# A change to a kernel

A Trainium2 kernel in raw Bass. Each change is traced through the code before it is run; then its result is given, and at the end why.

## The inputs

From the reference program:

~~~python
kernel_name = 'mk_gps_d1_gnn_r8_85a073'
~~~

The reference program's inputs, by name, type and shape:

~~~text
x: float32 [1250, 1024]
src: int32 [41250]
dst: int32 [41250]
L0_gnn_W: float32 [1024, 1024]
L0_gnn_b: float32 [1024]
L0_mix_Wq: float32 [1024, 1024]
L0_mix_bq: float32 [1024]
L0_mix_Wk: float32 [1024, 1024]
L0_mix_bk: float32 [1024]
L0_mix_Wv: float32 [1024, 1024]
L0_mix_bv: float32 [1024]
L0_mix_Wo: float32 [1024, 1024]
L0_mix_bo: float32 [1024]
L0_ffn_w1_w: float32 [512, 1024]
L0_ffn_w1_s: float32 [512]
L0_ffn_w2_w: float32 [512, 1024]
L0_ffn_w2_s: float32 [512]
L0_ffn_h1_w: float32 [512, 512]
L0_ffn_h1_s: float32 [512]
L0_ffn_h2_w: float32 [512, 512]
L0_ffn_h2_s: float32 [512]
L0_ffn_w3_w: float32 [1024, 512]
L0_ffn_w3_s: float32 [1024]
~~~

## The kernel

This version passes the check below. Parts that the changes do not touch are left out, as marked.

~~~python
from contextlib import ExitStack
import concourse.bass as bass
from concourse import mybir
F32 = mybir.dt.float32
F32R = mybir.dt.float32r
BF16 = mybir.dt.bfloat16
F16 = mybir.dt.float16
I32 = mybir.dt.int32
U16 = mybir.dt.uint16
I16 = mybir.dt.int16
ALU = mybir.AluOpType
ACT = mybir.ActivationFunctionType
AX = mybir.AxisListType
RMAX = bass.bass_isa.ReduceOp.max
P = 128
N = 1250
D = 1024
HID = 512
E = 41250
NT = -(-N // P)
KD = D // P
KH = HID // P
HALF = 512
NCH = -(-E // P)
ROWL = 328
STATIC_CHUNKS = 4
CAPACITY = STATIC_CHUNKS * P
LAST_FIRST = P * ROWL - CAPACITY
EXTRA_CHUNKS = 2
EX_COL = 64
PAIRS = STATIC_CHUNKS // 2
OH_BUFS = 5
KEY_BUFS = 4
WIN = 13
WCOLS = WIN * NT
WPT = -(-P // WIN)
NWIN = NT * WPT
ROW_COLS = ROWL + 2
THR_COL, FIRST_COL, FLAG_COL = 332, 340, 448
CHUNKS = [(0, 418), (418, 416), (834, 416)]
RING = 10
PHI_BUFS = 3
STAGE_A = 10
STAGE_B = 4
HI_ACT = 64
LO_POOL = 10
LO_DVE = 40
SECOND = 64
BY_HAND = (*range(66, 72), *range(74, 80))
LO_FIRST = (3, 5, 7)
WO_BUFS = 4
PH_BUFS = 3
XR_BUFS = 3
EXACT_COUNT = 4096
LN_EPS = 1e-5
DEN_EPS = 1e-6
NEVER = 2000
KV0, Q0, G0, M0, A0, B0, C0, D0, E0 = 0, 32, 48, 64, 72, 80, 88, 92, 96
NSLICE = 104
MIX_ORDER = [4, 5, 6, 7, 8, 9, 3, 2, 1, 0]
EARLY = [(f, o, 369) for o in (512, 881) for f in range(KD)]
LATE = [(f, o, 256) for o in (256, 0) for f in range(KD)]
PIECES = EARLY + LATE
LATE_BUFS = 4
def pieces_of(t):
    return range(2 * t, 2 * t + 2) if t < len(EARLY) // 2 else range(0)
def pieces_before(t):
    return len(EARLY) + (0 if t >= 4 else KD if t >= 2 else 2 * KD)
def tile_of(i):
    return i if i < NT else MIX_ORDER[i - NT]
GATED = [(f, c) for c in (2, 1, 0) for f in range(2)] + [(2 + f, c) for c in range(3) for f in range(2)]
def rows(t):
    return min(P, N - t * P)
# ... lines 74 to 91 left out
UNIT = units()
NBANK = 3
SLAB_END = {KV0 + KD * s + KD - 1: UNIT["kv", s, NT - 1] for s in range(4)}
# ... lines 95 to 98 left out
def windows_of(step):
    if 10 <= step < 35:
        return list(range(4 * (step - 10), 4 * (step - 9)))
    return []
def sums_of(step):
    return step + 1 + (step + 1) // NT
def width(w):
    return min(WIN, P - w % WPT * WIN)
def tile_ended(step):
    return [w // WPT for w in windows_of(step) if w % WPT == WPT - 1]
def build(nc, x, src_rows, dst_rows, wslices, wo, bkv, bq, gb, bo, scales, w3s, out):
    with ExitStack() as ctx:
        def sb(name, shape, dt, where=ctx):
            return where.enter_context(nc.sbuf_tensor(name, shape, dt))
        def sem(name):
            return ctx.enter_context(nc.semaphore(name))
        PS = ctx.enter_context(nc.psum_tensor("PS", [P, 8, 512], F32))
# ... lines 116 to 131 left out
        more_i = sb("more_i", [P, 1], I32)
        bounds = sb("bounds", [P, NWIN], I32)
        with ExitStack() as r1:
            stage_x = sb("stage_x", [P, STAGE_A - STAGE_B, 512], F32, r1)
        wo_sb = sb("wo_sb", [P, WO_BUFS, 512], F32)
        ph_in = sb("ph_in", [P, PH_BUFS, 418], F32)
        with ExitStack() as r2:
# ... lines 139 to 141 left out
            kraw = sb("kraw", [P, KEY_BUFS, WPT, STATIC_CHUNKS, 2], F32, r2)
            key_off = sb("key_off", [P, NWIN, 2], I16, r2)
            ex_src = sb("ex_src", [P, EXTRA_CHUNKS, P], BF16, r2)
            ex_dst = sb("ex_dst", [P, EXTRA_CHUNKS, WCOLS], BF16, r2)
# ... lines 146 to 165 left out
        with ExitStack() as r3:
# ... lines 167 to 172 left out
            below = sb("below", [P, ROWL], F32, r3)
            row_of = sb("row_of", [P, NWIN + 1], F32, r3)
            thr = sb("thr", [P, NWIN + 1], F32, r3)
            thr_g = sb("thr_g", [P, 1], F32, r3)
            first_d = sb("first_d", [P, 1], F32, r3)
            unsorted = sb("unsorted", [P, 1], F32, r3)
            start_g = sb("start_g", [P, 1], F32, r3)
            starts = sb("starts", [P, NWIN + 1], F32, r3)
            sizes = sb("sizes", [P, NWIN + 2], F32, r3)
            iota_i = sb("iota_i", [P, WCOLS], I32, r3)
            kvb = sb("kvb", [P, 2, 512], F32, r3)
# ... lines 184 to 201 left out
        phin_d = nc.dram_tensor("phin_d", [KD, P, N], F32, kind="Internal").ap()
        keys_d = nc.dram_tensor("keys_d", [P * ROWL, 2], F32, kind="Internal").ap()
        ct_d = nc.dram_tensor("ct_d", [NT, P, NT * P], U16, kind="Internal").ap()
        x1_d = nc.dram_tensor("x1_d", [N, D], F32, kind="Internal").ap()
        x2_d = nc.dram_tensor("x2_d", [N, D], F32, kind="Internal").ap()
# ... lines 207 to 293 left out
        def bank(i):
            return i % NBANK
        def wait_read(eng, i):
            eng.wait_ge(acc_free[bank(i)], i // NBANK + 1)
        def wait_full(eng, i):
            eng.wait_ge(acc_full, i + 1)
        def slice_ready(k):
            return k + 1 if k < M0 else k + 1 - KD
        def wait_released(eng, k):
            if k in (A0 - RING, A0 - RING + 1):
                wait_full(eng, UNIT["agg", 1, NT - 1])
            elif k in SLAB_END:
                wait_full(eng, SLAB_END[k])
            else:
                eng.wait_ge(w_used, k + 1 - sum(e < k for e in SLAB_END))
        def slot(k):
            return k % RING if k < M0 else (k - KD) % RING
        def hs1(hl, t):
            if t < NT - 2:
                k, o = 4 * (t % 2), t // 2 * P
                return act_t[0:rows(t), hl, k:k + 4, o:o + P]
            return ring[0:rows(t), 4 + t - (NT - 2), hl, :].rearrange("p (a b) -> p a b", a=4)
        def piece_in(i):
            n = PIECES[i][2]
            if i < len(EARLY):
                return ph_in[:, i % PH_BUFS, 0:n]
            j = (i - len(EARLY)) % LATE_BUFS
            return ph_in[:].rearrange("p a b -> p (a b)")[:, n * j:n * j + n]
        def as_rows(ap, half):
            return ap.rearrange("p (a b) -> p a b", a=4) if half else ap
        def h_rows(half, hl, t):
            return hs1(hl, t) if half else hs[0:rows(t), hl, t, :]
        slices = list(range(M0)) + list(range(A0, NSLICE))
        def stage_slot(n):
            return n % STAGE_A if n < SECOND else (n - SECOND) % STAGE_A
        stage_uses = [[n for n in range(len(slices)) if stage_slot(n) == i] for i in range(STAGE_A)]
        def stage_buf(n):
            i = stage_slot(n)
            return stage[:, i, :] if i < STAGE_B else stage_x[:, i - STAGE_B, :]
        def loads_freed_by(n):
            uses = stage_uses[stage_slot(n)]
            i = uses.index(n) + 1
            return [m for m in uses[i:i + 1] if not n < SECOND <= m or stage_slot(m) < STAGE_B]
        def weight_hi(eng, copy, n):
            k = slices[n]
            i = stage_slot(n)
            eng.wait_ge(stage_in[i], 16 * (stage_uses[i].index(n) + 1))
            if k >= RING:
                wait_released(eng, k - RING)
            copy(ring[:, slot(k), 0, :], stage_buf(n)).then_inc(w_hi, 1)
        def weight_lo(eng, n):
            k = slices[n]
            eng.wait_ge(w_hi, n + 1)
            if n:
                eng.wait_ge(w_ready, n)
            eng.tensor_tensor(ring[:, slot(k), 1, :], stage_buf(n),
                              ring[:, slot(k), 0, :].bitcast(F32), ALU.subtract).then_inc(w_ready, 1)
        def xrows(d, t):
            return d[t * P:t * P + rows(t), :]
        block = ctx.enter_context(nc.Block())
        @block.sync
        def _(sp):
# ... lines 356 to 370 left out
            def kvb_load(s):
                sp.wait_ge(s_done, (NT + 1) * (s - 1))
                sp.dma_start(kvb[:, s % 2, :], bkv[s:s + 1, :].to_broadcast([P, 512])).then_inc(kvb_in[s % 2], 16)
            def phin_store(f):
                sp.wait_ge(phin_ready, 3 * (f + 1))
                sp.dma_start(phin_d[f], phiq[:, f % PHI_BUFS, :]).then_inc(phin_stored[f % PHI_BUFS], 16)
            def keys_load(dt):
                if dt == 0:
                    sp.wait_ge(bounds_ready, 1)
                    sp.wait_ge(keys_stored, 16)
                if dt >= KEY_BUFS:
                    sp.wait_ge(kcur_ready, dt - KEY_BUFS + 1)
                for j in range(WPT):
                    w = WPT * dt + j
                    first = sp.value_load(bounds[0:1, w:w + 1], min_val=0, max_val=LAST_FIRST)
                    sp.dma_start(kraw[:, dt % KEY_BUFS, j],
                                 keys_d[bass.ds(first, CAPACITY), :].rearrange("(p c) k -> p c k", p=P)).then_inc(keys_got[dt], 16)
            for dt in range(KEY_BUFS):
                keys_load(dt)
            for step in range(64):
                if step in (NT + 1, 2 * NT + 1):
                    kvb_load(step // NT + 1)
                for dt in (tile_ended(step - 1) if step >= 1 else []):
                    sp.wait_ge(ct_ready, dt + 1)
                    sp.dma_start(ct_d[dt], ctile[:, dt % 2].rearrange("p a b -> p (a b)")).then_inc(ct_stored[dt % 2], 16)
# ... lines 396 to 404 left out
            def xh_load(i):
                t, half = divmod(i, 2)
                if i >= 2:
                    sp.wait_ge(x1_stored[half], 16 * t)
                sp.dma_start(xh[0:rows(t), half, :],
                             x[t * P:t * P + rows(t), half * 512:half * 512 + 512]).then_inc(xh_in[half], 16)
            def wo_load(i):
                half, p = divmod(i, KD)
                if i >= WO_BUFS:
                    wait_full(sp, UNIT["m", (i - WO_BUFS) // KD, (i - WO_BUFS) % KD])
                sp.dma_start(wo_sb[:, i % WO_BUFS, :], wo[p, :, half * 512:half * 512 + 512]).then_inc(wo_in[i % WO_BUFS], 16)
            def ph_load(i):
                f, o, n = PIECES[i]
                j = i - len(EARLY)
                if j >= LATE_BUFS:
                    sp.wait_ge(ph_lo, i - LATE_BUFS + 1)
                elif j >= 0:
                    sp.wait_ge(ph_lo, len(EARLY))
                elif i >= PH_BUFS:
                    sp.wait_ge(ph_lo, i - PH_BUFS + 1)
                sp.dma_start(piece_in(i), phin_d[f, :, o:o + n]).then_inc(
                    ph_late[j % LATE_BUFS] if j >= 0 else ph_loaded[i % PH_BUFS], 16)
            def xr_load(j):
                t, b = MIX_ORDER[j], j % XR_BUFS
                if j >= XR_BUFS:
                    sp.wait_ge(x2_stored[b], 16 * (j // XR_BUFS))
                    sp.wait_ge(xn_ready, NT + j - XR_BUFS + 1)
                sp.dma_start(xr[0:rows(t), b, :], xrows(x1_d, t)).then_inc(xr_in[b], 16)
# ... lines 433 to 481 left out
            def y_load(t):
                if t >= XR_BUFS:
                    sp.wait_ge(y_stored[t % XR_BUFS], 16 * (t // XR_BUFS))
                sp.dma_start(xr[0:rows(t), t % XR_BUFS, :], xrows(x2_d, t)).then_inc(y_in[t % XR_BUFS], 16)
# ... lines 486 to 504 left out
        def _(pool):
            chain = [0]
            def link(ins):
                chain[0] += 1
                ins.then_inc(pool_chain, 1)
                pool.wait_ge(pool_chain, chain[0])
            def load(n):
                pool.dma_start(stage_buf(n), wslices[n]).then_inc(stage_in[stage_slot(n)], 16)
# ... lines 513 to 517 left out
            def weights(n):
                if n >= HI_ACT and n not in BY_HAND:
                    weight_hi(pool, nc.gpsimd.tensor_copy, n)
                if n < LO_POOL and n not in LO_FIRST or LO_DVE <= n and n not in BY_HAND:
                    weight_lo(nc.gpsimd, n)
                if n >= KD:
                    reload(n)
            def reload(n):
                for m in loads_freed_by(n):
                    pool.wait_ge(w_ready, n + 1)
                    load(m)
# ... lines 529 to 533 left out
            nc.gpsimd.iota(iota_i[:], [[1, WCOLS]], base=0, channel_multiplier=0).then_inc(consts, 1)
            nc.gpsimd.iota(thr[:, 0:NWIN].rearrange("p (a b) -> p a b", a=NT), [[P, NT], [WIN, WPT]], base=0, channel_multiplier=0,
                           allow_small_or_imprecise_dtypes=True).then_inc(consts, 1)
            nc.gpsimd.iota(d_row[:, ROWL + 1:ROWL + 2], [[0, 1]], base=0, channel_multiplier=ROWL,
                           allow_small_or_imprecise_dtypes=True).then_inc(consts, 1)
            nc.gpsimd.memset(thr[:, NWIN:], float(NT * P)).then_inc(consts, 1)
            for n in range(KD):
                reload(n)
# ... lines 542 to 545 left out
            def slab_rest(first):
                for n in range(first, first + 6):
                    weight_lo(nc.gpsimd, n)
                for n in range(first, first + 8):
                    if n >= first + 6:
                        weights(n)
                    else:
                        reload(n)
            slab_rest(42)
            slab_rest(50)
            def ctu_load(t):
                if t >= 2:
                    pool.wait_ge(clo_ready, t - 1)
                pool.dma_start(ctu[:, t % 2].rearrange("p a b -> p (a b)"), ct_d[t]).then_inc(ctu_in[t % 2], 16)
            for b in range(PHI_BUFS):
                pool.wait_ge(phin_stored[b], 16 * len(range(b, KD, PHI_BUFS)))
            for b in range(2):
                pool.wait_ge(ct_stored[b], 16 * NT // 2)
            for t in range(2):
                ctu_load(t)
            for n in range(HI_ACT - 6, HI_ACT):
                weight_lo(nc.gpsimd, n)
            for n in range(HI_ACT - 6, HI_ACT):
                reload(n)
            for t in range(2, NT):
                ctu_load(t)
            pool.wait_ge(ph_lo, len(PIECES))
            wait_full(pool, UNIT["m", 1, KD - 1])
            for n in range(HI_ACT, HI_ACT + 2):
                weights(n)
            for n in range(SECOND + STAGE_B, SECOND + STAGE_A):
                load(n)
            for n in range(HI_ACT + 2, len(slices)):
                weights(n)
        @block.scalar
        def _(act):
            def ln_root(i):
                act.wait_ge(var_ready, i + 1)
                nc.scalar.activation(ln[0:rows(tile_of(i)), i % 2, 1:2], ln[0:rows(tile_of(i)), i % 2, 0:1],
                                     ACT.Sqrt).then_inc(std_ready, 1)
            def ln_apply(i):
                t = tile_of(i)
                r = rows(t)
                act.wait_ge(rstd_ready, i + 1)
                if i >= 2:
                    act.wait_ge(tr_done, 2 * (i - 1))
                if i < NT:
                    to, of = xn[0:r, i % 2, :], xrow[0:r, i % 2, :]
                else:
                    to, of = xn2[0:r, i % 2, :], xr[0:r, (i - NT) % XR_BUFS, :]
                nc.scalar.activation(to, of, ACT.Identity, bias=ln[0:r, i % 2, 5:6],
                                     scale=ln[0:r, i % 2, 4:5]).then_inc(xn_ready, 1)
            def transposed_hi(i):
                t = tile_of(i)
                for g in range(2):
                    act.wait_ge(tr_done, 2 * i + g + 1)
                    nc.scalar.activation(
                        act_t[:, 0, 4 * g:4 * g + 4, t * P:t * P + rows(t)],
                        PS[:, 5 + g, :].rearrange("p (a b) -> p a b", a=4)[:, :, 0:rows(t)],
                        ACT.Copy).then_inc(tr_hi, 1)
            def adj_out(w):
                dt, j = divmod(w, WPT)
                act.wait_ge(adj_done, w + 1)
                if j == 0 and dt >= 2:
                    act.wait_ge(ct_stored[dt % 2], 16 * (dt // 2))
                    act.wait_ge(csum_ready, dt - 1)
                n = width(w)
                nc.scalar.activation(
                    ctile[:, dt % 2, :, j * WIN:j * WIN + n],
                    PS[:, 5 + w % 2, 0:n * NT].rearrange("p (a b) -> p b a", a=n),
                    ACT.Copy).then_inc(cnt_ready, 1)
            def hi(n):
                weight_hi(act, lambda o, i: nc.scalar.activation(o, i, ACT.Copy), n)
            ln_root(0)
            hi(0)
            hi(1)
            ln_apply(0)
            hi(2)
            hi(3)
            transposed_hi(0)
            ln_root(1)
            hi(4)
            hi(5)
            ln_apply(1)
            for n in range(6, 10):
                hi(n)
            for step in range(40):
                r = rows(step % NT)
                if step < 9:
                    transposed_hi(step + 1)
                if step == 0:
                    ln_root(2)
                if step < 8:
                    ln_apply(step + 2)
                if step % NT == NT - 1:
                    for n in range(step // NT * KD + 10, step // NT * KD + 16):
                        hi(n)
                counted = windows_of(step - 1) if step else []
                for w in counted[:1]:
                    adj_out(w)
                act.wait_ge(kmin_ready, step + 1)
                nc.scalar.activation(kexp[0:r, step % 2, :], kmin[0:r, step % 2, :], ACT.Exp).then_inc(kexp_ready, 1)
                u = UNIT["kv", step // NT, step % NT]
                if step >= 2:
                    act.wait_ge(s_done, sums_of(step - 2))
                nc.scalar.activation(vt[0:r, step % 2, :], PS[0:r, bank(u), 256:512],
                                     ACT.Copy).then_inc(acc_free[bank(u)], 1)
                if step < 7:
                    ln_root(step + 3)
                for w in counted[1:]:
                    adj_out(w)
                if step % NT == NT - 1:
                    for n in range(step // NT * KD + 16, step // NT * KD + 18):
                        hi(n)
            act.wait_ge(consts, 3)
            s_ps = PS[:, 3:5, :].rearrange("p a (b c) -> p (a b) c", c=P)
            def sums_out():
                act.wait_ge(s_done, sums_of(39))
                for g in range(2):
                    o = slice(64 * g, 64 * g + 64)
                    nc.scalar.activation(st_blk[o, :, o], s_ps[o, :, o], ACT.Copy).then_inc(st_ready, 1)
                for i in range(2):
                    u = UNIT["z", i]
                    wait_full(act, u)
                    act.wait_ge(z_cleared, 1)
                    z_ps = PS[:, bank(u), :].rearrange("p (a b) -> p a b", a=4)
                    nc.scalar.activation(zblk[0:64, 4 * i:4 * i + 4, 0:64], z_ps[0:64, :, 0:64], ACT.Copy)
                    nc.scalar.activation(zblk[64:P, 4 * i:4 * i + 4, 64:P], z_ps[64:P, :, 64:P],
                                         ACT.Copy).then_inc(acc_free[bank(u)], 1)
            def den_copy(i):
                n = CHUNKS[i % 3][1]
                act.wait_ge(den_done, i + 1)
                if i >= 2:
                    act.wait_ge(phin_ready, i - 1)
                nc.scalar.activation(rec[:, i % 2, 0:n], PS[:, 3 + i % 2, 0:n], ACT.Identity,
                                     bias=eps_sb).then_inc(den_read, 1)
            act.wait_ge(small_in, 32)
            for i in range(24):
                f, c = divmod(i, 3)
                n = CHUNKS[c][1]
                u = UNIT["q", f, c]
                if i % 12 == 11:
                    for k in range(42 + 8 * (i // 12), 48 + 8 * (i // 12)):
                        hi(k)
                act.wait_ge(qmin_ready, i + 1)
                nc.scalar.activation(qmin[:, i % 2, 0:n], qmin[:, i % 2, 0:n], ACT.Exp).then_inc(qact_ready, 1)
                if i >= 2:
                    act.wait_ge(phiq_ready, i - 1)
                nc.scalar.activation(qrel[:, i % 2, 0:n], PS[:, bank(u), 0:n], ACT.Relu,
                                     bias=bq_sb[:, f:f + 1]).then_inc(acc_free[bank(u)], 1)
                if i == 0:
                    sums_out()
                if i >= 2:
                    den_copy(i - 2)
                if i % 12 == 11:
                    for k in range(48 + 8 * (i // 12), 50 + 8 * (i // 12)):
                        hi(k)
            def h_out(half, t):
                u = UNIT["h", half, t]
                wait_full(act, u)
                nc.scalar.activation(h_rows(half, 0, t), as_rows(PS[0:rows(t), bank(u), :], half), ACT.Copy,
                                     scale=dinv[0:rows(t), t:t + 1]).then_inc(hs_hi, 1)
            def cf_out(t):
                act.wait_ge(ctu_in[t % 2], 16 * (t // 2 + 1))
                if t >= 2:
                    wait_full(act, UNIT["agg", 1, t - 2])
                nc.scalar.activation(cf[:, t % 2], ctu[:, t % 2], ACT.Copy).then_inc(cf_ready, 1)
            act.wait_ge(deg_copied, 1)
            nc.scalar.activation(deg[:, 1, :], deg[:, 0, :], ACT.Sqrt).then_inc(root_deg, 1)
            act.wait_ge(dinv_ready, 1)
            for b in range(2):
                act.wait_ge(ct_stored[b], 16 * NT // 2)
            for t in range(NT):
                if t == NT - 1:
                    for n in range(58, HI_ACT):
                        hi(n)
                h_out(0, t)
                if t < 2:
                    den_copy(22 + t)
            for t in range(NT):
                h_out(1, t)
                if t in (4, 6):
                    cf_out((t - 4) // 2)
            def m_out(half, p):
                u = UNIT["m", half, p]
                wait_full(act, u)
                to = m1[:, 0, p, :] if half else ring[:, slot(M0 + p), 0, :]
                nc.scalar.activation(to, PS[:, bank(u), :], ACT.Copy).then_inc(m_hi, 1)
            wait_full(act, UNIT["h", 1, NT - 1])
            for p in range(KD):
                m_out(0, p)
            def ph_split(i):
                f, o, n = PIECES[i]
                j = i - len(EARLY)
                if j >= 0:
                    act.wait_ge(ph_late[j % LATE_BUFS], 16 * (j // LATE_BUFS + 1))
                else:
                    act.wait_ge(ph_loaded[i % PH_BUFS], 16 * (i // PH_BUFS + 1))
                nc.scalar.activation(act_t[:, 0, f, o:o + n], piece_in(i), ACT.Copy).then_inc(ph_hi, 1)
# ... lines 745 to 790 left out
                        act.wait_ge(hid_lo, 12)
                    if j >= 2:
                        act.wait_ge(g_lo, j - 1)
                    nc.scalar.activation(hb[:, i % 2, 0:n], PS[:, bank(u), 0:n], ACT.Gelu,
                                         scale=scl[:, 2 + g, f:f + 1]).then_inc(acc_free[bank(u)], 1)
                    wait_read(act, u)
                    to = hid_t if g else act_t
                    nc.scalar.activation(to[:, 0, f, o:o + n], hb[:, i % 2, 0:n], ACT.Copy).then_inc(g_hi, 1)
        @block.vector
        def _(dve):
            chain = [0]
            def link(ins):
                chain[0] += 1
                ins.then_inc(dve_chain, 1)
                dve.wait_ge(dve_chain, chain[0])
            def ln_stats(i):
                t = tile_of(i)
                r = rows(t)
                src = xrow[0:r, i % 2, :] if i < NT else xr[0:r, (i - NT) % XR_BUFS, :]
                for g in range(2):
                    link(dve.bn_stats(stats[0:r, i % 2, 6 * g:6 * g + 6], src[:, 512 * g:512 * g + 512]))
                link(dve.bn_aggr(mv[0:r, i % 2, :], stats[0:r, i % 2, :]))
                dve.tensor_scalar(ln[0:r, i % 2, 0:1], mv[0:r, i % 2, 1:2], LN_EPS, None,
                                  ALU.add).then_inc(var_ready, 1)
            def newton(v, root, y, tmp, tmp2, last):
                link(dve.reciprocal(y, root))
                link(dve.tensor_tensor(tmp, y, y, ALU.mult))
                link(dve.tensor_tensor(tmp2, tmp, v, ALU.mult))
                link(dve.tensor_scalar(tmp, tmp2, -0.5, 1.5, ALU.mult, ALU.add))
                return dve.tensor_tensor(last, y, tmp, ALU.mult)
            def ln_finish(i):
                r = rows(tile_of(i))
                v, root, y, t3, out, shift = [ln[0:r, i % 2, j:j + 1] for j in range(6)]
                dve.wait_ge(std_ready, i + 1)
                dve.wait_ge(var_ready, i + 1)
                link(dve.reciprocal(y, root))
                link(dve.tensor_scalar(t3, y, y, v, ALU.mult, ALU.mult))
                link(dve.tensor_scalar(t3, t3, -0.5, 1.5, ALU.mult, ALU.add))
                link(dve.tensor_scalar(out, y, t3, None, ALU.mult))
                dve.tensor_scalar(shift, mv[0:r, i % 2, 0:1], out, -1.0, ALU.mult, ALU.mult).then_inc(rstd_ready, 1)
            def transposed_lo(i):
                t = tile_of(i)
                for g in range(2):
                    dve.wait_ge(tr_hi, 2 * i + g + 1)
                    o = slice(t * P, t * P + rows(t))
                    dve.tensor_tensor(act_t[:, 1, 4 * g:4 * g + 4, o],
                                      PS[:, 5 + g, :].rearrange("p (a b) -> p a b", a=4)[:, :, 0:rows(t)],
                                      act_t[:, 0, 4 * g:4 * g + 4, o].bitcast(F32), ALU.subtract).then_inc(tr_lo, 1)
            def edge_keys():
                dve.wait_ge(edges_in, 32)
                dve.wait_ge(consts, 7)
                link(dve.tensor_scalar(e_hi[:], e_src[:], 7, None, ALU.logical_shift_right))
                link(dve.tensor_scalar(e_src[:], e_src[:], P - 1, None, ALU.bitwise_and))
                link(dve.tensor_copy(keys[:, 0:ROWL, 0], e_src[:]))
                dve.scalar_tensor_tensor(keys[:, 0:ROWL, 1], e_dst[:, 0:ROWL], float(NT), e_hi[:], ALU.mult, ALU.add).then_inc(keys_ready, 1)
                dve.wait_ge(keys_ready, 1)
            def edge_constants():
                link(dve.memset(key_off[:, :, 0], 0.0))
                link(dve.tensor_scalar(key_off[:, :, 1], thr[:, 0:NWIN], float(-NT), None, ALU.mult))
                link(dve.tensor_copy(iota_c[:], iota_i[:]))
                for j in range(2):
                    link(dve.tensor_copy(iota_2[:, :, j], iota_i[:]))
                link(dve.tensor_copy(ident_u[:], ident[:]))
            def edge_rows():
                link(dve.tensor_copy(d_row[:, 0:ROWL + 1], e_dst[:]))
                link(dve.tensor_copy(first_d[:], d_row[:, 0:1]))
                link(dve.memset(first_d[0:1], -1.0))
                link(dve.tensor_scalar(row_of[:], thr[:], first_d[:], None, ALU.is_gt))
                dve.scalar_tensor_tensor(row_of[:], thr[:], d_row[:, ROWL:ROWL + 1], row_of[:], ALU.is_le,
                                         ALU.mult).then_inc(rows_known, 1)
            def edge_order():
                link(dve.tensor_tensor(below[:], d_row[:, 0:ROWL], d_row[:, 1:ROWL + 1], ALU.is_gt))
                link(dve.tensor_reduce(unsorted[:], below[:], AX.X, ALU.max))
            def edge_starts():
                a = slice(0, NWIN + 1)
                dve.wait_ge(rows_got, 1)
                link(dve.tensor_copy(thr_g[a], PS[a, 7, THR_COL:THR_COL + 1]))
                link(dve.tensor_scalar(below[a], PS[a, 7, 0:ROWL], thr_g[a], None, ALU.is_lt))
                link(dve.tensor_reduce(start_g[a], below[a], AX.X, ALU.add))
                dve.tensor_tensor(start_g[a], start_g[a], PS[a, 7, ROWL + 1:ROWL + 2], ALU.add).then_inc(starts_known, 1)
            def edge_bounds():
                dve.wait_ge(starts_got, 1)
                link(dve.tensor_copy(starts[0:1], PS[0:1, 7, FIRST_COL:FIRST_COL + NWIN + 1]))
                link(dve.tensor_copy(sizes[0:1, NWIN:NWIN + 1], PS[0:1, 7, FLAG_COL:FLAG_COL + 1]))
                link(dve.tensor_tensor(sizes[0:1, 0:NWIN], starts[0:1, 1:NWIN + 1], starts[0:1, 0:NWIN], ALU.subtract))
                link(dve.tensor_scalar(sizes[0:1, 0:NWIN], sizes[0:1, 0:NWIN], float(CAPACITY), None, ALU.is_gt))
                link(dve.tensor_reduce(sizes[0:1, NWIN + 1:NWIN + 2], sizes[0:1, 0:NWIN + 1], AX.X, ALU.max))
                link(dve.tensor_scalar(more_i[0:1], sizes[0:1, NWIN + 1:NWIN + 2], 1.0, None, ALU.min))
                dve.tensor_scalar(bounds[0:1], starts[0:1, 0:NWIN], 0.0, float(LAST_FIRST), ALU.max,
                                  ALU.min).then_inc(bounds_ready, 1)
            trips = dve.alloc_register("extra_trips")
            dve.reg_mov(trips, 0)
            clears = dve.alloc_register("cleared_groups")
            dve.reg_mov(clears, 0)
            def group_keys(dt):
                dve.wait_ge(keys_got[dt], 16 * WPT)
                dve.tensor_tensor(kcur[:, dt % 2], kraw[:, dt % KEY_BUFS].rearrange("p w c k -> p w k c"),
                                  key_off[:, WPT * dt:WPT * (dt + 1), :].unsqueeze(3).to_broadcast([P, WPT, 2, STATIC_CHUNKS]),
                                  ALU.add).then_inc(kcur_ready, 1)
                dve.wait_ge(kcur_ready, dt + 1)
            def window(w):
                dt, j = divmod(w, WPT)
                b = w % OH_BUFS
                if w >= OH_BUFS:
                    dve.wait_ge(adj_done, w - OH_BUFS + 1)
                if j == 0:
                    group_keys(dt)
                def pairs(k, n):
                    return k.rearrange("p (a b) -> p a b", b=2).unsqueeze(2).to_broadcast([P, PAIRS, n, 2])
                def count(n):
                    return iota_2[:, 0:n, :].unsqueeze(1).to_broadcast([P, PAIRS, n, 2])
                dve.tensor_tensor(oh_src[:, b], count(P), pairs(kcur[:, dt % 2, j, 0], P), ALU.is_equal)
                dve.tensor_tensor(oh_dst[:, b], count(WCOLS), pairs(kcur[:, dt % 2, j, 1], WCOLS),
                                  ALU.is_equal).then_inc(onehot, 1)
            def all_counts(dt, more):
                with dve.If(more > 0):
                    for j in range(WPT):
                        w = WPT * dt + j
                        n = width(w)
                        to = ctile[:, dt % 2, :, j * WIN:j * WIN + n]
                        dve.reg_add(clears, clears, 1)
                        dve.memset(to, 0.0).then_inc(ex_cleared, 1)
                        with dve.Fori(0, ROWL, EXTRA_CHUNKS) as c:
                            for k in range(EXTRA_CHUNKS):
                                at = bass.ds(c + k, 1)
                                dve.tensor_scalar(ex_src[:, k, :], iota_c[:, 0:P], keys[:, at, 0], None, ALU.is_equal)
                                ins = dve.tensor_scalar(ex_dst[:, k, :], iota_c[:], keys[:, at, 1],
                                                        float(-NT * (P * dt + WIN * j)), ALU.subtract, ALU.is_equal)
                            ins.then_inc(ex_ready, 1)
                            dve.reg_add(trips, trips, 1)
                            cleared, used = dve.snap(clears), dve.snap(trips)
                            dve.wait_ge(ex_cleared, cleared)
                            dve.wait_ge(ex_used, used)
                            dve.tensor_tensor(to, to, PS[:, 7, EX_COL:EX_COL + n * NT].rearrange("p (a b) -> p b a", a=n),
                                              ALU.add).then_inc(ex_added, 1)
                            dve.wait_ge(ex_added, dve.snap(trips))
            def count_tile(dt, more):
                dve.wait_ge(cnt_ready, WPT * (dt + 1))
                all_counts(dt, more)
                c = ctile[:, dt % 2, dt, :]
                dve.tensor_tensor(c, c, ident_u[:], ALU.add).then_inc(ct_ready, 1)
                dve.wait_ge(ct_ready, dt + 1)
                if dt >= 2:
                    dve.wait_ge(deg_done, dt - 1)
                link(dve.tensor_tensor(cadd[:, 0:5], ctile[:, dt % 2, 0:5], ctile[:, dt % 2, 5:10], ALU.add))
                link(dve.tensor_tensor(cadd[:, 5:7], cadd[:, 0:2], cadd[:, 2:4], ALU.add))
                link(dve.tensor_tensor(cadd[:, 7], cadd[:, 5], cadd[:, 6], ALU.add))
                dve.tensor_tensor(csum[:, dt % 2, :], cadd[:, 7], cadd[:, 4], ALU.add).then_inc(csum_ready, 1)
                dve.wait_ge(csum_ready, dt + 1)
                link(dve.tensor_reduce(cmx[:, dt:dt + 1], csum[:, dt % 2, :], AX.X, ALU.max))
            dve.wait_ge(x_in[0], 16)
            ln_stats(0)
            ln_finish(0)
            dve.wait_ge(x_in[1], 16)
            ln_stats(1)
            transposed_lo(0)
            weight_lo(dve, LO_FIRST[0])
            ln_finish(1)
            for n in LO_FIRST[1:]:
                weight_lo(dve, n)
            dve.wait_ge(x_in[0], 32)
            ln_stats(2)
            edge_parts = {1: edge_keys, 2: edge_constants, 3: edge_rows, 4: edge_order, 5: edge_starts, 7: edge_bounds}
            dve_more = None
            for step in range(40):
                s, t = divmod(step, NT)
                r = rows(t)
                b = step % 2
                if step < 9:
                    transposed_lo(step + 1)
                if step == 0:
# ... lines 962 to 967 left out
                link(dve.tensor_tensor(kb[0:r, b, :], PS[0:r, bank(u), 0:256], kvb[0:r, s % 2, 0:256], ALU.add))
                dve.tensor_scalar(kmin[0:r, b, :], kb[0:r, b, :], 0.0, None, ALU.min).then_inc(kmin_ready, 1)
                if step < 7:
                    dve.wait_ge(x_in[(step + 3) % 2], 16 * ((step + 3) // 2 + 1))
# ... lines 972 to 997 left out
                if t == NT - 1:
                    for n in range(8 * s + 16, 8 * s + 18):
                        if n < LO_DVE:
                            weight_lo(dve, n)
                for dt in (tile_ended(step - 1) if step >= 1 else []):
                    count_tile(dt, dve_more)
                if step == 38:
# ... lines 1005 to 1009 left out
            def q_min(i):
                f, c = divmod(i, 3)
                n = CHUNKS[c][1]
                u = UNIT["q", f, c]
                wait_full(dve, u)
                dve.tensor_scalar(qmin[:, i % 2, 0:n], PS[:, bank(u), 0:n], bq_sb[:, f:f + 1], 0.0,
                                  ALU.add, ALU.min).then_inc(qmin_ready, 1)
            def q_add(i):
                f, c = divmod(i, 3)
                o, n = CHUNKS[c]
                dve.wait_ge(qact_ready, i + 1)
                wait_read(dve, UNIT["q", f, c])
                if f >= PHI_BUFS and c == 0:
                    dve.wait_ge(phin_stored[f % PHI_BUFS], 16 * (f // PHI_BUFS))
                dve.tensor_tensor(phiq[:, f % PHI_BUFS, o:o + n], qmin[:, i % 2, 0:n], qrel[:, i % 2, 0:n],
                                  ALU.add).then_inc(phiq_ready, 1)
            def den_invert(i):
                n = CHUNKS[i % 3][1]
                dve.wait_ge(den_read, i + 1)
                dve.reciprocal(rec[:, i % 2, 0:n], rec[:, i % 2, 0:n]).then_inc(rec_ready, 1)
            def den_apply(i):
                f, c = divmod(i, 3)
                o, n = CHUNKS[c]
                dve.wait_ge(rec_ready, i + 1)
                dve.wait_ge(phiq_ready, i + 1)
                dve.tensor_tensor(phiq[:, f % PHI_BUFS, o:o + n], phiq[:, f % PHI_BUFS, o:o + n], rec[:, i % 2, 0:n],
                                  ALU.mult).then_inc(phin_ready, 1)
# ... lines 1037 to 1054 left out
            def h_lo(half, t):
                r = rows(t)
                u = UNIT["h", half, t]
                dve.wait_ge(hs_hi, NT * half + t + 1)
                dve.scalar_tensor_tensor(h_rows(half, 1, t), as_rows(PS[0:r, bank(u), :], half), dinv[0:r, t:t + 1],
                                         h_rows(half, 0, t).bitcast(F32), ALU.mult, ALU.subtract).then_inc(acc_free[bank(u)], 1)
            def c_lo(t):
                dve.wait_ge(cf_ready, t + 1)
                if t >= 1:
                    wait_full(dve, UNIT["agg", 1, t - 1])
                dve.tensor_tensor(clo[:], ctu[:, t % 2], cf[:, t % 2].bitcast(F32), ALU.subtract).then_inc(clo_ready, 1)
# ... lines 1066 to 1087 left out
            def m_lo(half, p):
                u = UNIT["m", half, p]
                dve.wait_ge(m_hi, KD * half + p + 1)
                if half:
                    to, hi = m1[:, 1, p, :], m1[:, 0, p, :]
                else:
                    to, hi = ring[:, slot(M0 + p), 1, :], ring[:, slot(M0 + p), 0, :]
                dve.tensor_tensor(to, PS[:, bank(u), :], hi.bitcast(F32), ALU.subtract).then_inc(acc_free[bank(u)], 1)
            for p in range(KD):
                m_lo(0, p)
            def ph_rest(i):
                f, o, n = PIECES[i]
                dve.wait_ge(ph_hi, i + 1)
                dve.tensor_tensor(act_t[:, 1, f, o:o + n], piece_in(i),
                                  act_t[:, 0, f, o:o + n].bitcast(F32), ALU.subtract).then_inc(ph_lo, 1)
# ... lines 1103 to 1109 left out
            def mix_bias(j):
                r, b = rows(MIX_ORDER[j]), j % XR_BUFS
                dve.wait_ge(bo_in, 16)
                dve.wait_ge(xr_in[b], 16 * (j // XR_BUFS + 1))
                link(dve.tensor_tensor(xr[0:r, b, :], xr[0:r, b, :], bo_sb[0:r, :], ALU.add))
            def mix_out(half, j):
                t = MIX_ORDER[j]
                r = rows(t)
                u = UNIT["mix", half, t]
                wait_full(dve, u)
                dve.wait_ge(xr_in[j % XR_BUFS], 16 * (j // XR_BUFS + 1))
                a = xr[0:r, j % XR_BUFS, 512 * half:512 * half + 512]
                dve.tensor_tensor(a, PS[0:r, bank(u), :], a, ALU.add).then_inc(acc_free[bank(u)], 1)
# ... lines 1123 to 1183 left out
                    o = slice(512 * h, 512 * h + 512)
                    dve.tensor_tensor(xn2[0:r, h, 0:512], PS[0:r, bank(u), :], w3s_sb[0:r, o], ALU.mult).then_inc(acc_free[bank(u)], 1)
                    wait_read(dve, u)
                    dve.tensor_tensor(xr[0:r, t % XR_BUFS, o], xr[0:r, t % XR_BUFS, o], xn2[0:r, h, 0:512],
                                      ALU.add).then_inc(y_ready, 1)
        @block.tensor
        def _(pe):
            def open_unit(u):
                if u >= NBANK:
                    pe.wait_ge(acc_free[bank(u)], u // NBANK)
                return bank(u)
            def transpose_tile(i):
                t = tile_of(i)
                r = rows(t)
                src = xn if i < NT else xn2
                pe.wait_ge(xn_ready, i + 1)
                if i >= 1:
                    pe.wait_ge(tr_lo, 2 * i)
                for g in range(2):
                    for j in range(4):
                        e = 4 * g + j
                        ins = pe.transpose(PS[:, 5 + g, j * P:j * P + r], src[0:r, i % 2, e * P:(e + 1) * P],
                                           ident[0:r, 0:r])
                    ins.then_inc(tr_done, 1)
            def node_rows(hl, k, t):
                return act_t[:, hl, k, t * P:t * P + rows(t)]
            def gemm_rows(u, t, k0, first, last, fresh=False):
                b = open_unit(u)
                out_ap = PS[0:rows(t), b, :]
                for k in range(KD):
                    if fresh and k % 4 == 0:
                        pe.wait_ge(tr_lo, 2 * t + 1 + k // 4)
                    if fresh and t == 0 and k == 4:
                        transpose_tile(1)
                    if first:
                        pe.wait_ge(w_ready, slice_ready(k0 + k))
                    pe.matmul(out_ap, node_rows(0, k, t), ring[:, slot(k0 + k), 0, :], start=(k == 0), stop=False)
                    pe.matmul(out_ap, node_rows(1, k, t), ring[:, slot(k0 + k), 0, :], start=False, stop=False)
                    ins = pe.matmul(out_ap, node_rows(0, k, t), ring[:, slot(k0 + k), 1, :], start=False, stop=(k == KD - 1))
                    if last and k < KD - 1:
                        ins.then_inc(w_used, 1)
                ins.then_inc(acc_full, 1)
            def kv_sum(step):
                s, t = divmod(step, NT)
                r = rows(t)
                pe.wait_ge(phik_ready, step + 1)
                wait_read(pe, UNIT["kv", s, t])
                for p in range(2):
                    o = 256 * (s % 2) + P * p
                    ins = pe.matmul(PS[:, 3 + s // 2, o:o + P], vt[0:r, step % 2, P * p:P * (p + 1)],
                                    phik[0:r, step % 2, P * p:P * (p + 1)], start=(t == 0 and p == 0),
                                    stop=False, skip_group_check=True)
                ins.then_inc(s_done, 1)
                if t == NT - 1:
                    pe.wait_ge(ksum_ready, step + 1)
                    pe.wait_ge(kvb_in[s % 2], 16 * (s // 2 + 1))
                    for p in range(2):
                        o = 256 * (s % 2) + P * p
                        ins = pe.matmul(PS[:, 3 + s // 2, o:o + P], kvb[:, s % 2, 256 + P * p:256 + P * (p + 1)],
                                        ksum[:, 256 * s + P * p:256 * s + P * (p + 1)], start=False,
                                        stop=True, skip_group_check=True)
                    ins.then_inc(s_done, 1)
            trips = pe.alloc_register("extra_trips_pe")
            pe.reg_mov(trips, 0)
            def window(w):
                b = 5 + w % 2
                o = w % OH_BUFS
                pe.wait_ge(onehot, w + 1)
                if w >= 2:
                    pe.wait_ge(cnt_ready, w - 1)
                for j in range(STATIC_CHUNKS):
                    n = width(w) * NT
                    ins = pe.matmul(PS[:, b, 0:n], oh_src[:, o, j // 2, :, j % 2], oh_dst[:, o, j // 2, 0:n, j % 2],
                                    start=(j == 0), stop=(j == STATIC_CHUNKS - 1))
                ins.then_inc(adj_done, 1)
            def all_counts(more):
                with pe.If(more > 0):
                    for j in range(WPT):
                        with pe.Fori(0, ROWL, EXTRA_CHUNKS):
                            pe.reg_add(trips, trips, 1)
                            pe.wait_ge(ex_ready, pe.snap(trips))
                            for k in range(EXTRA_CHUNKS):
                                ins = pe.matmul(PS[:, 7, EX_COL:EX_COL + WCOLS], ex_src[:, k, :], ex_dst[:, k, :],
                                                start=(k == 0), stop=(k == EXTRA_CHUNKS - 1))
                            ins.then_inc(ex_used, 1)
            def degree(dt, more):
                all_counts(more)
                pe.wait_ge(csum_ready, dt + 1)
                pe.matmul(PS[0:rows(dt), 7, dt:dt + 1], csum[:, dt % 2, 0:rows(dt)], ones[:, 0:1],
                          start=True, stop=True).then_inc(deg_done, 1)
            def group_rows():
                a = slice(0, NWIN + 1)
                pe.wait_ge(rows_known, 1)
                pe.matmul(PS[a, 7, 0:ROW_COLS], row_of[:], d_row[:], start=True, stop=True)
                pe.matmul(PS[a, 7, THR_COL:THR_COL + 1], thr[0:1], ones[0:1, 0:1], start=True, stop=True).then_inc(rows_got, 1)
            def group_starts():
                a = slice(0, NWIN + 1)
                pe.wait_ge(starts_known, 1)
                pe.matmul(PS[0:1, 7, FIRST_COL:FIRST_COL + NWIN + 1], start_g[a], ident[a, a], start=True, stop=True)
                pe.matmul(PS[0:1, 7, FLAG_COL:FLAG_COL + 1], unsorted[:], ones[:, 0:1], start=True, stop=True).then_inc(starts_got, 1)
            pe_more = None
            pe.wait_ge(consts, 1)
            transpose_tile(0)
            for step in range(40):
                s, t = divmod(step, NT)
                if 1 <= step < 9:
                    transpose_tile(step + 1)
                if step == 10:
                    pe.wait_ge(bounds_ready, 1)
                    pe_more = pe.value_load(more_i[0:1, 0:1], min_val=0, max_val=1)
                gemm_rows(UNIT["kv", s, t], t, KV0 + KD * s, t == 0, t == NT - 1, s == 0)
                if step == 4:
                    group_rows()
                if step == 6:
                    group_starts()
                counted = windows_of(step - 1) if step >= 1 else []
                for w in counted[:2]:
                    window(w)
                if step >= 1:
                    kv_sum(step - 1)
                for w in counted[2:]:
                    window(w)
                for dt in (tile_ended(step - 3) if step >= 3 else []):
                    degree(dt, pe_more)
            def key_sums():
                kv_sum(39)
                pe.wait_ge(consts, 2)
                pe.wait_ge(ksum_ready, 40)
                for i in range(2):
                    u = UNIT["z", i]
                    b = open_unit(u)
                    for j in range(4):
                        ins = pe.matmul(PS[:, b, P * j:P * (j + 1)], ksum[:, P * (4 * i + j):P * (4 * i + j + 1)], ones[:],
                                        start=True, stop=True)
                    ins.then_inc(acc_full, 1)
            def gemm_cols(u, f, c, k0, nk, x_t, first, last):
                o, n = CHUNKS[c]
                b = open_unit(u)
                out_ap = PS[:, b, 0:n]
                for k in range(nk):
                    if first:
                        pe.wait_ge(w_ready, slice_ready(k0 + k))
                    w = [ring[:, slot(k0 + k), hl, f * P:(f + 1) * P] for hl in range(2)]
                    pe.matmul(out_ap, w[0], x_t[:, 0, k, o:o + n], start=(k == 0), stop=False)
                    pe.matmul(out_ap, w[0], x_t[:, 1, k, o:o + n], start=False, stop=False)
                    ins = pe.matmul(out_ap, w[1], x_t[:, 0, k, o:o + n], start=False, stop=(k == nk - 1))
                    if last and k < nk - 1:
                        ins.then_inc(w_used, 1)
                ins.then_inc(acc_full, 1)
            def denominator(i):
                f, c = divmod(i, 3)
                o, n = CHUNKS[c]
                for j in range(2):
                    wait_read(pe, UNIT["z", j])
                pe.wait_ge(st_ready, 2)
                pe.wait_ge(phiq_ready, i + 1)
                if i >= 2:
                    pe.wait_ge(den_read, i - 1)
                pe.matmul(PS[:, 3 + i % 2, 0:n], zblk[:, f, :], phiq[:, f % PHI_BUFS, o:o + n],
                          start=True, stop=True).then_inc(den_done, 1)
            for i in range(24):
                f, c = divmod(i, 3)
                gemm_cols(UNIT["q", f, c], f % 4, c, Q0 + KD * (f // 4), KD, act_t, f % 4 == 0 and c == 0,
                          f % 4 == 3 and c == 2)
                if i == 0:
                    key_sums()
                if i >= 2:
                    denominator(i - 2)
            pe_big = None
            for half in range(2):
                for t in range(NT):
                    u = UNIT["h", half, t]
                    gemm_rows(u, t, G0 + KD * half, t == 0, t == NT - 1)
                    if half == 0 and t < 2:
                        denominator(22 + t)
            def m_unit(half, p):
                u = UNIT["m", half, p]
                i = KD * half + p
                b = open_unit(u)
                pe.wait_ge(st_ready, 2)
                pe.wait_ge(wo_in[i % WO_BUFS], 16 * (i // WO_BUFS + 1))
                pe.matmul(PS[:, b, :], st_blk[:, p, :], wo_sb[:, i % WO_BUFS, :], start=True, stop=True).then_inc(acc_full, 1)
            for p in range(KD):
                m_unit(0, p)
            pe.wait_ge(big_ready, 1)
            pe_big = pe.value_load(big_i[0:1, 0:1], min_val=0, max_val=2 * E)
            for t in range(NT):
                for half in range(2):
                    u = UNIT["agg", half, t]
                    b = open_unit(u)
                    out_ap = as_rows(PS[0:rows(t), b, :], half)
                    pe.wait_ge(cf_ready, t + 1)
                    if t == 0:
                        for j in range(NT):
                            wait_read(pe, UNIT["h", half, j])
                    for st in range(NT):
                        lhs = cf[0:rows(st), t % 2, st, 0:rows(t)]
                        pe.matmul(out_ap, lhs, h_rows(half, 0, st), start=(st == 0), stop=False)
                        if st < NT - 1:
                            pe.matmul(out_ap, lhs, h_rows(half, 1, st), start=False, stop=False)
                    with pe.If(pe_big > EXACT_COUNT):
                        pe.wait_ge(clo_ready, t + 1)
                        for st in range(NT):
                            for hl in range(2):
                                pe.matmul(out_ap, clo[0:rows(st), st, 0:rows(t)], h_rows(half, hl, st),
                                          start=False, stop=False)
                    st = NT - 1
                    pe.matmul(out_ap, cf[0:rows(st), t % 2, st, 0:rows(t)], h_rows(half, 1, st),
                              start=False, stop=True).then_inc(acc_full, 1)
            def mix(half, t):
                u = UNIT["mix", half, t]
                b = open_unit(u)
                out_ap = PS[0:rows(t), b, :]
                for k in range(KD):
                    m = [m1[:, hl, k, :] if half else ring[:, slot(M0 + k), hl, :] for hl in range(2)]
                    pe.matmul(out_ap, node_rows(0, k, t), m[0], start=(k == 0), stop=False)
                    pe.matmul(out_ap, node_rows(1, k, t), m[0], start=False, stop=False)
                    ins = pe.matmul(out_ap, node_rows(0, k, t), m[1], start=False, stop=(k == KD - 1))
                    if half == 0 and t == MIX_ORDER[-1] and k < KD - 1:
                        ins.then_inc(w_used, 1)
                ins.then_inc(acc_full, 1)
# ... lines 1405 to 1453 left out
_OUT = ((N, D), "float32")
def kernel(**inputs):
# ... lines 1456 to 1472 left out
    a = {
        "x": g["x"],
        "src_rows": src.reshape(P, ROWL),
        "dst_rows": np.concatenate([dst[:-1].reshape(P, ROWL), dst[ROWL::ROWL, None]], 1),
        "wslices": wslices,
        "wo": wo.reshape(KD, P, D),
# ... lines 1479 to 1487 left out
    for name, v in a.items():
        v = np.ascontiguousarray(v)
        arrays[f"in_{name}_dram"] = v
        args.append(nc.dram_tensor(f"in_{name}_dram", v.shape, mybir.dt.from_np(v.dtype), kind="ExternalInput").ap())
    args.append(nc.dram_tensor("out_0_dram", _OUT[0], F32, kind="ExternalOutput").ap())
# ... lines 1493 to 1496 left out
~~~

## The check

Each version is built for the chip and then run in the instruction-level simulator with its race detector on. The run must end, and the outputs must be finite and agree with the reference within bounds. A version can fail by a data race, a semaphore race, a deadlock, NaN or inf, wrong values, a read of memory that it has not written, or a refusal by the build. The simulator fills memory that was never written with NaN and refuses most reads of bytes that still belong to an earlier tile. The race detector takes semaphore waits and drains, with what follows from them, as order. Queue order serves between TensorE's matmuls and transposes, except in the row-tile case below; on another engine it does not order a compute instruction's write after an earlier compute instruction's read, whatever the distance. It also counts as data races, when nothing orders them, two engines on one PSUM bank and 32-partition quadrant, reads included; two matmuls from different row tiles of one tiling mode into one bank and quadrant; and two Pool instructions in which different Q7 cores both read or both write the same 16 partitions, the cores being counted from each operand's start partition. A wait on an engine's compute instruction covers its earlier compute instructions. Most reads of SBUF or PSUM bytes last written under another tensor's name are refused, padding included.

## Change 1, to the kernel above

~~~diff
--- before.py
+++ after.py
@@ -641,7 +641,7 @@
                     for n in range(step // NT * KD + 10, step // NT * KD + 16):
                         hi(n)
                 counted = windows_of(step - 1) if step else []
-                for w in counted[:1]:
+                for w in counted[:2]:
                     adj_out(w)
                 act.wait_ge(kmin_ready, step + 1)
                 nc.scalar.activation(kexp[0:r, step % 2, :], kmin[0:r, step % 2, :], ACT.Exp).then_inc(kexp_ready, 1)
@@ -652,7 +652,7 @@
                                      ACT.Copy).then_inc(acc_free[bank(u)], 1)
                 if step < 7:
                     ln_root(step + 3)
-                for w in counted[1:]:
+                for w in counted[2:]:
                     adj_out(w)
                 if step % NT == NT - 1:
                     for n in range(step // NT * KD + 16, step // NT * KD + 18):
@@ -1266,8 +1266,7 @@
                                 ins = pe.matmul(PS[:, 7, EX_COL:EX_COL + WCOLS], ex_src[:, k, :], ex_dst[:, k, :],
                                                 start=(k == 0), stop=(k == EXTRA_CHUNKS - 1))
                             ins.then_inc(ex_used, 1)
-            def degree(dt, more):
-                all_counts(more)
+            def degree(dt):
                 pe.wait_ge(csum_ready, dt + 1)
                 pe.matmul(PS[0:rows(dt), 7, dt:dt + 1], csum[:, dt % 2, 0:rows(dt)], ones[:, 0:1],
                           start=True, stop=True).then_inc(deg_done, 1)
@@ -1303,8 +1302,10 @@
                     kv_sum(step - 1)
                 for w in counted[2:]:
                     window(w)
+                for dt in (tile_ended(step - 2) if step >= 2 else []):
+                    all_counts(pe_more)
                 for dt in (tile_ended(step - 3) if step >= 3 else []):
-                    degree(dt, pe_more)
+                    degree(dt)
             def key_sums():
                 kv_sum(39)
                 pe.wait_ge(consts, 2)
~~~

### Trace

1. The diff, in order.
 - Hunks 1 and 2 (ACT, main step loop): two `adj_out` calls instead of one come before `act.wait_ge(kmin_ready, step + 1)`, and two instead of three come after the `vt` copy. Touched: PSUM banks 5 and 6, `ctile`, `adj_done`, `cnt_ready`.
 - Hunk 3 (PE): `degree` loses `all_counts(more)` and its argument.
 - Hunk 4 (PE): `all_counts(pe_more)` runs for `tile_ended(step - 2)`, and `degree(dt)` stays at `tile_ended(step - 3)`. Touched: bank 7, `ex_ready`, `ex_used`, the `trips` register.

2. Can ACT now wait for a window that PE only reaches after ACT's own `kexp`? PE's step order is `gemm_rows`, `for w in counted[:2]: window(w)`, `kv_sum(step - 1)`, `counted[2:]`.
 - Step 11, windows 0 to 3: `gemm_rows` is unit `kv` 11, whose `acc_free` comes from the `vt` copy three units back, already issued by ACT.
 - `window(1)` needs `onehot` 2; `if w >= 2` skips its `cnt_ready` wait.
 - Step 20, windows 36 to 39: `window(37)` waits `cnt_ready` 36, meaning windows 0 to 35, which ACT finished in step 19.
 - Step 35, windows 96 to 99: `window(97)` waits `cnt_ready` 96, counted in step 34.
 None needs ACT's `kexp` of that step. Where DVE calls its `window(w)` is in omitted lines, but hunk 1 leaves those calls alone; both sides still index by `windows_of(step - 1)`.

3. Does the moved second `adj_out` meet the tile-start waits on `ct_stored` and `csum_ready`? They apply at j = 0, w = 10·dt. Modulo 4 that is 0 for even dt and 2 for odd dt, never 1. So the moved window's tile was opened by an earlier ACT call, whose `act.wait_ge(csum_ready, dt - 1)` already covers DVE's reads of that `ctile` slot. The `ctile` overwrite stays ordered.

4. Banks 5 and 6: `adj_out(w)` reads bank 5 + w % 2 after `act.wait_ge(adj_done, w + 1)`; PE rewrites that bank in `window(w + 2)` after `cnt_ready` w + 1, which includes window w. `ACT.Copy` and its operands are unchanged. In the step loop, transposes on these banks end with tile 9, issued in PE step 8. No collision.

5. Schedule of `tile_ended`. Last windows 9, 19, 29, 39, 49 … 99 fall in steps s0 = 12, 14, 17, 19, 22 … 34. `all_counts` for dt now runs at s0 + 2 (14, 16, 19 … 36), `degree(dt)` at s0 + 3 (15, 17, 20 … 37). The smallest gap between ends is 2, so `all_counts` for dt + 1 comes at s0 + 4 or later, after `degree(dt)`. All ten tiles get both calls before step 39. `pe_more` is loaded at step 10, before the first use at 14.

6. Taken branch, `more > 0`: does PE meet DVE? DVE stays in `count_tile` at the end of its step s0 + 1, waiting on `ex_used`. For dt = 0 that is DVE step 13. PE reaches `all_counts` at the end of step 14, after `kv_sum(13)`, which needs `phik_ready` 14 and nothing from DVE step 14. `window(11)`, the fourth of that step, waits `cnt_ready` 10, so `adj_out(9)` must be done. That is index 1 of ACT step 14, now before the `kmin_ready` wait for step 14, which DVE cannot yet give. So the moved call lets PE through. The old text put `kv_sum(14)` ahead of the branch at step 15, needing DVE step 14: a cycle. The passing version therefore points to `more` being 0 under the check.

7. Bank 7 in that branch: DVE adds from `EX_COL` after `ex_used`, and waits `ex_added` before the next `ex_ready`; PE's next matmul waits `ex_ready`. `degree` writes columns 0 to 9 only after `pe.wait_ge(csum_ready, dt + 1)`, which follows DVE's last read. The two regions hold closed groups, so the bits cleared by a start lose no pending sum; the Trainium skill says a start clears bits over the bank and not data.

8. Untaken branch: no semaphore moves, `trips` stays 0, and `degree` runs the same matmul at the same step. The `csum_ready` wait stays inside `degree`. DVE's overwrite of `csum` still waits `deg_done` dt - 1. No caller of `degree` with two arguments is printed elsewhere.

9. Weighing. No race, no new cycle and no changed value is found; the move pairs the extra-count loop with DVE's step on both sides. Riskiest new access: ACT's early read of bank 5 + w % 2 for index 1, closed by `act.wait_ge(adj_done, w + 1)` together with PE issuing `counted[:2]` before `kv_sum(step - 1)`. The forecast is that this version passes.

Verdict before the run: it passes the check (chance of passing: 95 in 100).

### Result

The version passed the check. It also gave the right result on a Trainium2 chip.

## Why change 1 passed

A near version deadlocked:

~~~text
DeadlockException: Deadlock detected!
simulate(): machine quiescent with 25 timeline(s) still parked — deadlock:
  core 0 I-11704: parked on SemWait { wait: SyncWait { sync_type: semaphore, id: 159, ant_name: Some("cnt_ready"), wait_mode: sem_ge_imm, wait_value: Some(14), wait_reg: None }, receive_overhead_ns: 29 }
  core 0 I-1880: parked on SemWait { wait: SyncWait { sync_type: semaphore, id: 115, ant_name: Some("w_ready"), wait_mode: sem_ge_imm, wait_value: Some(19), wait_reg: None }, receive_overhead_ns: 8 }
[cut]
~~~

From that version to this one:

~~~diff
--- before.py
+++ after.py
@@ -642,5 +642,5 @@
                         hi(n)
                 counted = windows_of(step - 1) if step else []
-                for w in counted[:1]:
+                for w in counted[:2]:
                     adj_out(w)
                 act.wait_ge(kmin_ready, step + 1)
@@ -653,5 +653,5 @@
                 if step < 7:
                     ln_root(step + 3)
-                for w in counted[1:]:
+                for w in counted[2:]:
                     adj_out(w)
                 if step % NT == NT - 1:
@@ -874,5 +874,5 @@
                 link(dve.tensor_copy(sizes[0:1, NWIN:NWIN + 1], PS[0:1, 7, FLAG_COL:FLAG_COL + 1]))
                 link(dve.tensor_tensor(sizes[0:1, 0:NWIN], starts[0:1, 1:NWIN + 1], starts[0:1, 0:NWIN], ALU.subtract))
-                link(dve.tensor_scalar(sizes[0:1, 0:NWIN], sizes[0:1, 0:NWIN], 300.0, None, ALU.is_gt))
+                link(dve.tensor_scalar(sizes[0:1, 0:NWIN], sizes[0:1, 0:NWIN], float(CAPACITY), None, ALU.is_gt))
                 link(dve.tensor_reduce(sizes[0:1, NWIN + 1:NWIN + 2], sizes[0:1, 0:NWIN + 1], AX.X, ALU.max))
                 link(dve.tensor_scalar(more_i[0:1], sizes[0:1, NWIN + 1:NWIN + 2], 1.0, None, ALU.min))
~~~

In the taken branch, the place most likely to break is PE's path to `all_counts`. DVE ends step 13 in `count_tile(0, …)`, waiting for `ex_used`, so it cannot issue step 14's `kmin_ready` (value 15). PE runs `all_counts` only at the end of step 14, after windows 12 to 15. `window(15)` executes `pe.wait_ge(cnt_ready, w - 1)`, value 14, so `adj_out(13)` must be done. That is index 1 of ACT's step 14.

The line that keeps this right is `for w in counted[:2]:`, which puts `adj_out(13)` before `act.wait_ge(kmin_ready, step + 1)`.

The near version has `counted[:1]`. There ACT waits for DVE, DVE for PE, and PE for ACT. The message's `cnt_ready` wait for 14 fits `window(15)`. The other wait, `w_ready` 19, is likely a consequence, because slice 18's `hi` comes only at ACT step 19. The near version's `300.0` made the branch run: `E` is 41,250 edges, and over 100 windows they average about 412.

The rule comes from the code's waits; the message fits it. The kernel before the change has the same cycle when the branch is taken, yet it passes, so the check's inputs likely leave `more_i` at 0. The taken branch in this version is then likely not run.

The trace in hindsight. The forecast was right. For the run that passed, steps 2 to 4 and 8 carry it, because the branch was likely not taken. Step 6 covers the taken branch: the moved `adj_out` lets PE reach `all_counts` while DVE is stopped.

Its numbers are false: "window(11), the fourth of that step, waits cnt_ready 10, so adj_out(9) must be done". PE step 14 takes windows 12 to 15. The fourth is `window(15)`, which waits for 14, hence `adj_out(13)`. `adj_out(9)` falls in ACT step 13, so the numbers as written would not show that the move is needed.

Step 9 named the bank read as riskiest; the index 1 order before `kmin_ready` is what the near version's failure shows. Steps 2 and 6 rest partly on left-out DVE lines (`onehot` and `phik_ready`). The near version's message supports the cycle. The pass does not test it, because the taken branch of this version was likely not run.

To carry over. When a conditional loop shared by two engines moves in a step schedule, list every wait the consumer passes before reaching it, with the actual window indices. Check that none needs a third engine that is itself waiting for the producer stopped in that loop.
